# Four-layer graph attention network over 4096 nodes with packed neighbour lists

A Trainium2 kernel in Tile, and a series of changes to it. Each change is traced through the code, then its result is given.

Each layer handles 32 row tiles of 128 nodes: a `RowTile` gathers its neighbours' projected rows from `vals` in two halves, forms masked softmax weights on ScalarE and VectorE, and accumulates the weighted sum by matmuls in PSUM. A `Projection` turns each finished row tile `y` into its row of the next layer's `vals` and `e`, in the steps transpose, copy, multiply, row, edge and store. In layers 2 and 3 the last 3 and 1 blocks of four row tiles are computed densely by the generator `whole_rows`, whose units are interleaved with the gathered tiles by `whole`. The scheduler adds all semaphores from the reads and writes in code order, and a pool slot passes on only after every access of its earlier tile. `Layer.close` overlaps the end of one layer with the first loads and first half tiles of the next. A layer 3 row tile takes two banks of `ptwo[0]` or `ptwo[1]`, and `whole_rows` takes four of `pfour`. The Trainium skill ("PSUM — Partial Sum Buffer") gives each partition eight 2 KiB banks, one per `bank` tile, so these pools have two, two and four slots.

## The inputs

The reference program's inputs, by name, type and shape:

~~~text
x: float32 [4096, 256]
adj: int32 [4096, 4096]
L0_gnn_W: float32 [256, 256]
L0_gnn_a_src: float32 [4, 64]
L0_gnn_a_dst: float32 [4, 64]
L1_gnn_W: float32 [4, 256, 64]
L1_gnn_a: float32 [4, 128, 1]
L2_gnn_W1: float32 [256, 256]
L2_gnn_b1: float32 [256]
L2_gnn_W2: float32 [256, 256]
L2_gnn_b2: float32 [256]
L2_gnn_W3: float32 [256, 256]
L2_gnn_b3: float32 [256]
L2_gnn_a: float32 [2, 256]
L3_gnn_W: float32 [256, 256]
L3_gnn_a: float32 [512, 1]
L3_gnn_fc_W: float32 [512, 256]
~~~

## The kernel

This version passes the check below. Parts that the changes do not touch are left out, as marked.

~~~python
from contextlib import ExitStack
import concourse.bass as bass
import concourse.tile as tile
from concourse import mybir
from concourse.masks import make_identity
from concourse._compat import with_exitstack
F32 = mybir.dt.float32
F16 = mybir.dt.float16
BF16 = mybir.dt.bfloat16
FP8 = mybir.dt.float8e4
I32 = mybir.dt.int32
I8 = mybir.dt.int8
U8 = mybir.dt.uint8
AF = mybir.ActivationFunctionType
ALU = mybir.AluOpType
AX = mybir.AxisListType
PSUM = bass.MemoryType.PSUM
DRAM = bass.MemoryType.DRAM
P = 128
N = 4096
F = 256
NT = N // P
KT = F // P
BT = 4
W = BT * P
NB = NT // BT
JG = 8
NEG_SLOPE = 0.2
SLOPE = 1.0 - NEG_SLOPE
EPS = 1e-5
BANK = 512
SHIFT = 40.0
ONE = 56.0
H4, D4 = 4, 64
C4 = D4 + 1
VW = 2 * C4 * 3
NG = 13
NP = NG + 1
CAP = NG * P
HALF = NP // 2
LEAD = 6
MIX = 17
FRONT = 6
NODES = tuple(MIX * P if t < FRONT else N for t in range(NG))
MC = P + 4
EDGE = 64.0
HEADS = (4, 4, 2, 2)
WIDTH = (65, 65, 129, 257)
VALS = tuple(h * w for h, w in zip(HEADS, WIDTH))
LOGS = (3, 3, 2, 1)
EXPS = (1, 1, 0, 0)
TERMS = tuple(a + b for a, b in zip(LOGS, EXPS))
ROW = tuple(v + 2 * t for v, t in zip(VALS, TERMS))
KEXP = 10.0
WHOLE = (0, 0, 3, 1)
LEAST = 2.0611536224385579e-09
# ... lines 57 to 77 left out
WINDOW = windows()
assert all(a >= FRONT for (m, j), (a, _) in WINDOW.items() if j >= MIX)
WMAX = max(n for _, n in WINDOW.values()) * P
def to_tiles(ap):
    return ap.rearrange("(t p) f -> p t f", p=P)
@with_exitstack
def kernel_body(ctx: ExitStack, tc: tile.TileContext, ins: dict, out: bass.AP):
    nc = tc.nc
    const = ctx.enter_context(tc.tile_pool(name="const", bufs=1))
    dram = ctx.enter_context(tc.tile_pool(name="xs", bufs=1, space=DRAM))
    ident = const.tile([P, P], F32, name="ident")
    make_identity(nc, ident)
    shared = {
        "ident": ident,
        "idx": const.tile([P, NT, NG], I32, name="idx"),
        "flag": const.tile([1, 1], I32, name="flag"),
        "shift1": const.tile([P, 1], F32, name="shift1"),
        "shift2": const.tile([P, 1], F32, name="shift2"),
        "shift3": const.tile([4, 4], F32, name="shift3"),
        "zero": const.tile([4, 4], F32, name="zero"),
        "maskC": dram.tile([NT, P, NP, P], U8, name="maskC"),
        "maskW": dram.tile([NB, P, NT, BT, MC], U8, name="maskW"),
        "d": [const.tile([P, NT, TERMS[n]], F32, name=f"d{n}") if WHOLE[n] else None for n in range(4)],
        "v": [dram.tile([N, ROW[n]], F32, name=f"vals{n}") for n in range(4)],
        "e": [dram.tile([NT, TERMS[n], P], F32, name=f"edge{n}") for n in range(4)],
        "x": [None] + [dram.tile([N, F], F32, name=f"xp{n}") for n in (1, 2, 3)],
# ... lines 104 to 116 left out
def load_vec(nc, col, vec):
    with nc.allow_non_contiguous_dma(reason="a short vector onto the partitions"):
        nc.sync.dma_start(out=col, in_=vec.rearrange("(p o) -> p o", o=1))
class Program:
    def __init__(self, tc, ctx, ins, out, shared):
        self.tc, self.nc, self.ins, self.out, self.shared = tc, tc.nc, ins, out, shared
        self.ctx = ctx
# ... lines 124 to 133 left out
    def pool(self, name, bufs, **kw):
        return self.ctx.enter_context(self.tc.tile_pool(name=name, bufs=bufs, **kw))
    @staticmethod
    def bank(pool):
        return pool.tile([P, BANK], F32, name="bank")
    def weights(self, n):
        nc, ins, H = self.nc, self.ins, HEADS[n]
        V = F if n < 3 else 2 * F
        wext = self.wpool.tile([P, KT, 2 * F + 4 * H4], F32, name="wext")
        ablks, nats, brow = [], [], None
        if n < 2:
            nc.sync.dma_start(out=wext[:, :, :F], in_=to_tiles(ins[f"W{n}T"]))
            for k, a in enumerate(("src", "dst")):
                ablk = self.small.tile([P, KT, H4], F32, name=f"ablk{k}")
# ... lines 148 to 154 left out
        elif n == 2:
            nc.sync.dma_start(out=wext[:, :, :F], in_=to_tiles(ins["W23T"]))
            for k in range(2):
                ablk = self.small.tile([P, KT, 2], F32, name=f"ablk{k}")
# ... lines 159 to 163 left out
            brow = self.small.tile([1, F + 3 * H], F32, name="brow")
            nc.sync.dma_start(out=brow[:, :F], in_=ins["b23"].rearrange("(o f) -> o f", o=1))
            ones = self.small.tile([1, P], F32, name="ones")
            nc.vector.memset(ones, 1.0)
            self.ones = ones
        else:
            fc = to_tiles(ins["fc3"])
            for k in range(2):
                nc.sync.dma_start(out=wext[:, :, k * F:(k + 1) * F], in_=fc[:, k * KT:(k + 1) * KT, :])
                ablk = self.small.tile([P, KT, 1], F32, name=f"ablk{k}")
                for q in range(KT):
                    load_vec(nc, ablk[:, q, 0:1], ins["a3"][(k * KT + q) * P:(k * KT + q + 1) * P])
                ablks.append(ablk)
                nats.append(ins["W3T"])
        T = TERMS[n]
        def scaled(dst, src, k):
            nc.vector.tensor_scalar(dst[:, k * T:(k + 1) * T], src, SLOPE, None, op0=ALU.mult)
            if k == 1:
                nc.vector.tensor_scalar(dst[:, 2 * T:3 * T], src, NEG_SLOPE, None, op0=ALU.mult)
                if n == 3:
                    nc.vector.tensor_scalar(dst[:, 3 * T:4 * T], src, -NEG_SLOPE, None, op0=ALU.mult)
        for k in range(2):
            nat = self.io.tile([P, KT, F], F32, name="nat")
            nc.sync.dma_start(out=nat, in_=to_tiles(nats[k]))
            for m in range(KT):
                pw = self.bank(self.banks)
                for q in range(KT):
                    nc.tensor.matmul(pw[:, :T], nat[:, q, m * P:(m + 1) * P], ablks[k][:, q, :],
                                     start=(q == 0), stop=(q == KT - 1))
                scaled(wext[:, m, V:], pw[:, :T], k)
            if n == 2:
                bcol = self.small.tile([P, KT], F32, name=f"bcol{k}")
                for q in range(KT):
                    load_vec(nc, bcol[:, q:q + 1], ins["b21" if k == 0 else "b22"][q * P:(q + 1) * P])
                pb = self.bank(self.banks)
                for q in range(KT):
                    nc.tensor.matmul(pb[:1, :T], bcol[:, q:q + 1], ablks[k][:, q, :],
                                     start=(q == 0), stop=(q == KT - 1))
                scaled(brow[:, V:], pb[:1, :T], k)
        return wext, brow
    def lists(self, ctx):
        tc, nc, ins, shared = self.tc, self.nc, self.ins, self.shared
        def pool(name, bufs):
            return ctx.enter_context(tc.tile_pool(name=name, bufs=bufs))
        cst, rawp, mkp, ohp = pool("icst", 1), pool("raw", 4), pool("imk", 2), pool("oh", 8)
        wk, cmp_ = pool("iwk", 2), pool("cm", 3)
        iotaI = wk.tile([P, WMAX], I32, name="iotaI", bufs=1)
        nc.gpsimd.iota(iotaI, pattern=[[1, WMAX]], base=1, channel_multiplier=0)
        iota = cst.tile([P, WMAX], F16, name="iota")
        nc.vector.tensor_copy(iota, iotaI)
        node = cst.tile([P, NT], I32, name="node")
        nc.gpsimd.iota(node, pattern=[[P, NT]], base=0, channel_multiplier=1)
        dig = cst.tile([P, NT, 4], FP8, name="dig")
        nc.vector.memset(dig, 0.0)
        for k, sh in enumerate((8, 4, 0)):
            d = cst.tile([P, NT], I32, name=f"d{k}")
            nc.vector.tensor_scalar(d, node, sh, 15, op0=ALU.logical_shift_right, op1=ALU.bitwise_and)
            nc.vector.tensor_copy(dig[:, :, k], d, saturate=False)
        digw = dig.rearrange("p j c -> p (j c)").bitcast(I32)
        ones = cst.tile([P, P], BF16, name="ones")
        nc.vector.memset(ones, 1.0)
        tri = cst.tile([P, P], BF16, name="tri")
        nc.gpsimd.affine_select(out=tri, in_=ones, pattern=[[1, P]], compare_op=ALU.is_gt, fill=0.0,
                                base=0, channel_multiplier=-1)
        bt = cst.tile([P, BT, NT], BF16, name="bt")
        tot = cst.tile([P, BT], BF16, name="tot")
        nc.gpsimd.affine_select(out=tot, in_=ones[:, :BT], pattern=[[-NT, BT]], compare_op=ALU.is_ge, fill=0.0,
                                base=0, channel_multiplier=1)
        nc.gpsimd.affine_select(out=tot, in_=tot, pattern=[[NT, BT]], compare_op=ALU.is_ge, fill=0.0,
# ... lines 233 to 240 left out
        lo = cst.tile([P, NT, NT], F16, name="lo")
        wid = cst.tile([P, NT, NT], F16, name="wid")
# ... lines 243 to 257 left out
        total = cst.tile([P, NT], F32, name="total")
        bad = cst.tile([P, BT, NT], F32, name="bad")
        nc.vector.memset(bad, 0.0)
        class Block:
            def __init__(self, blk):
                self.blk = blk
                self.mk = mkp.tile([P, NT, BT, MC], U8, name="mk")
                self.red = wk.tile([P, BT, NT], F32, name="red")
            def prepare(self, part):
# ... lines 267 to 270 left out
                for q in range(q0, q1, 2):
                    raw = rawp.tile([P, 2, W], I32, name="raw")
# ... lines 273 to 282 left out
            def places(self):
# ... lines 284 to 286 left out
                hit = wk.tile([P, BT, NT], BF16, name="hit")
# ... lines 288 to 292 left out
                totals = wk.tile([P, P], BF16, name="totals")
# ... lines 294 to 300 left out
                self.place = wk.tile([P, BT, NT], F32, name="place")
# ... lines 302 to 306 left out
                for col in (wid[:, ms, :], None):
                    off = wk.tile([P, BT, NT], F32, name="off")
# ... lines 309 to 313 left out
                self.num = wk.tile([P, BT, NG, 4], F32, name="num")
            def pack(self, it):
                m, mk = self.blk * BT + it, self.mk
                cm = cmp_.tile([P, NP, P], U8, name="cm")
# ... lines 318 to 325 left out
                for j in order:
                    a, n = WINDOW[m, j]
                    oh = ohp.tile([P, WMAX], BF16, name="oh")
# ... lines 329 to 345 left out
                t = wk.tile([P, NG], F32, name="t")
# ... lines 347 to 363 left out
        col = wk.tile([P, 2], F32, name="col", bufs=1)
# ... lines 365 to 370 left out
        worst = wk.tile([1, 1], F32, name="worst", bufs=1)
        nc.vector.tensor_reduce(worst, pf[:1, :P], AX.X, ALU.max)
        nc.vector.tensor_copy(shared["flag"], worst)
    def run(self):
        ins, nc = self.ins, self.nc
        w0 = self.weights(0)
        layer = Layer(self, 0)
        with ExitStack() as ctx:
            lists = self.lists(ctx)
            xin = ctx.enter_context(self.tc.tile_pool(name="xin", bufs=4))
            line = []
            for m in range(NT + 5):
                if m < BT or (m % BT == 0 and m < (LEAD + 1) * BT):
                    next(lists)
                if m < NT:
                    x = xin.tile([P, F], F32, name="x")
                    nc.sync.dma_start(out=x, in_=ins["x"][m * P:(m + 1) * P, :])
                    line.append(Projection(self, 0, w0, x, m, (self.ptwo[0], self.ptwo[1], self.pfour)))
                for k, step in enumerate(Projection.STEPS):
                    if 0 <= m - k < NT:
                        step(line[m - k])
            for m in range(NT):
                layer.part(m, 0)
                if m + LEAD < NT:
                    next(lists)
                layer.part(m, 1)
            for _ in lists:
                pass
        self.g1 = self.pool("g1", 14)
        self.bk, self.vp, self.dp = self.pool("bk", 1), self.pool("vp", 6), self.pool("dp", 8)
        self.mwp = self.pool("mwp", 2)
        for n in (1, 2, 3):
            following = Layer(self, n)
            layer.close(following)
            following.steps()
            layer = following
        layer.close(None)
class Projection:
    def __init__(self, prog, n, weights, x, m, banks=None):
        self.prog, self.n, self.weights, self.x, self.m = prog, n, weights, x, m
        self.nc, self.shared = prog.nc, prog.shared
        self.banks = banks or (prog.banks,) * 3
    def transpose(self):
        self.pt = self.prog.bank(self.banks[0])
        for k in range(KT):
            self.nc.tensor.transpose(self.pt[:, k * P:(k + 1) * P], self.x[:, k * P:(k + 1) * P],
                                     self.shared["ident"])
    def copy(self):
        self.xT = self.prog.io.tile([P, KT, P], F32, name="xT")
        self.nc.scalar.copy(self.xT, self.pt[:, :F].rearrange("p (k i) -> p k i", k=KT))
    def multiply(self):
        nc, n, H, T = self.nc, self.n, HEADS[self.n], TERMS[self.n]
        wext, brow = self.weights
        def product(c0, c1):
            pp = self.prog.bank(self.banks[1])
            for k in range(KT):
                nc.tensor.matmul(pp[:, :c1 - c0], self.xT[:, k, :], wext[:, k, c0:c1],
                                 start=(k == 0), stop=(k == KT - 1 and brow is None))
            if brow is not None:
                nc.tensor.matmul(pp[:, :c1 - c0], self.prog.ones, brow, start=False, stop=True)
            return pp
        if n < 3:
            self.prods = [(product(0, F + 2 * T + H), 0, H)]
        else:
            self.prods = [(product(0, F), 0, 1), (product(F, 2 * F + 2 * T + H), 1, 2)]
    def row(self):
        nc, n, sh = self.nc, self.n, self.shared
        H, D, T, A, m = HEADS[n], WIDTH[n] - 1, TERMS[n], LOGS[n], self.m
        row = self.prog.io.tile([P, ROW[n]], F32, name="row")
        vals = row[:, :VALS[n]].rearrange("p (h c) -> p h c", h=H)
        self.terms = row[:, VALS[n]:].rearrange("p (k t) -> p k t", k=2)
        sc = self.prods[-1][0][:, F:]
        nc.scalar.activation(vals[:, :, D:], sc[:, 2 * T:2 * T + H].rearrange("p (h o) -> p h o", o=1), AF.Exp)
        st = sc[:, :2 * T].rearrange("p (k t) -> p k t", k=2)
        nc.vector.tensor_copy(self.terms[:, :, :A], st[:, :, :A])
        if WHOLE[n]:
            nc.vector.tensor_copy(sh["d"][n][:, m, :], st[:, 1, :])
        if EXPS[n]:
            nc.scalar.activation(self.terms[:, :, A:], st[:, :, A:], AF.Exp, bias=sh["shift1"])
        for pp, h0, h1 in self.prods:
            nc.vector.tensor_tensor(vals[:, h0:h1, :D], pp[:, :F].rearrange("p (h c) -> p h c", h=h1 - h0),
                                    vals[:, h0:h1, D:].to_broadcast([P, h1 - h0, D]), op=ALU.mult)
        nc.sync.dma_start(out=sh["v"][n][m * P:(m + 1) * P, :], in_=row)
    def edge(self):
        self.pe = self.prog.bank(self.banks[2])
        self.nc.tensor.transpose(self.pe[:TERMS[self.n], :P], self.terms[:, 0, :], self.shared["ident"])
    def store(self):
        n, nc, T = self.n, self.nc, TERMS[self.n]
        erow = self.prog.io.tile([4, P], F32, name="erow")
        shift = self.shared["shift3"] if n < 3 else self.shared["zero"]
        nc.scalar.activation(erow[:T, :], self.pe[:T, :P], AF.Identity, bias=shift[:T, LOGS[n]:LOGS[n] + 1])
        nc.sync.dma_start(out=self.shared["e"][n][self.m], in_=erow[:T, :])
    STEPS = (transpose, copy, multiply, row, edge, store)
    def all(self):
        for step in self.STEPS:
            step(self)
class RowTile:
    def __init__(self, layer, m):
        self.layer, self.m = layer, m
        self.slots = {}
        self.accs = None
    def place(self, pos):
        L, n = self.layer, self.layer.n
        per = 1 if n == 3 else 2
        s = pos // per
        if s not in self.slots:
            pool = L.prog.g1 if n == 3 and pos >= HALF else L.prog.g0
            self.slots[s] = pool.tile([P, 2 * ROW[0]], F32, name="G")
        c = (pos % per) * ROW[n]
        return self.slots[s][:, c:c + ROW[n]]
    def load(self, half):
        L, m, n = self.layer, self.m, self.layer.n
        prog, nc, sh = L.prog, L.nc, L.shared
        if half == 0:
            self.S = prog.ld.tile([P, H4, P], F32, name="S")
            nc.sync.dma_start(out=self.S[:, :TERMS[n]], in_=sh["e"][n][m].partition_broadcast(P))
            self.mk = prog.ld.tile([P, NP, P], U8, name="mk")
            nc.sync.dma_start(out=self.mk, in_=sh["maskC"][m])
        else:
            self.y = L.load_x(m)
        for pos in range(HALF * half, HALF * (half + 1)):
            if pos == FRONT:
                nc.sync.dma_start(out=self.place(pos), in_=sh["v"][n][m * P:(m + 1) * P, :])
                continue
            t = pos - (pos > FRONT)
            nc.gpsimd.indirect_dma_start(
                out=self.place(pos), out_offset=None, in_=sh["v"][n][:NODES[t], :],
                in_offset=bass.IndirectOffsetOnAxis(ap=sh["idx"][:, m, t:t + 1], axis=0))
    def half(self, half):
        L, n, nc = self.layer, self.layer.n, self.layer.nc
        prog, sh, S = L.prog, L.shared, self.S
        H, Wd, V, T, A = HEADS[n], WIDTH[n], VALS[n], TERMS[n], LOGS[n]
        if self.accs is None:
            pool = prog.ptwo[1 if n == 3 and self.m % 2 else 0]
            self.accs = [prog.bank(pool) for _ in range(2 if n == 3 else 1)]
        accs = self.accs
        G = [self.place(half * HALF + k) for k in range(HALF)]
        mh = self.mk[:, half * HALF:(half + 1) * HALF, :]
        w = [prog.wp.tile([P, HALF, P], F32, name="w") for _ in range(H)]
        def d(k, h):
            return G[k][:, V + T + h:V + T + h + 1]
        if n == 3:
            for k in range(HALF):
                nc.scalar.activation(w[0][:, k, :], S[:, 0, :], AF.Relu, bias=d(k, 0))
            nc.scalar.activation(w[1], w[0], AF.Exp, scale=-1.0)
            nc.vector.tensor_tensor(w[1], w[1], mh, op=ALU.mult)
            nc.scalar.activation(w[0], w[0], AF.Exp, bias=sh["shift2"])
            nc.vector.tensor_tensor(w[0], w[0], mh, op=ALU.mult)
            heads = (1, 0)
        else:
            for h in range(A, T):
                for k in range(HALF):
                    nc.vector.tensor_scalar(w[h][:, k, :], S[:, h, :], d(k, h), LEAST, op0=ALU.mult, op1=ALU.max)
                nc.vector.tensor_tensor(w[h], w[h], mh, op=ALU.mult)
            for h in range(A):
                for k in range(HALF):
                    nc.scalar.activation(w[h][:, k, :], S[:, h, :], AF.Exp, bias=d(k, h))
                nc.vector.scalar_tensor_tensor(w[h], w[h], LEAST, mh, op0=ALU.max, op1=ALU.mult)
            heads = list(range(A, H)) + list(range(A))
        for h in heads:
            for k in range(HALF):
                pos = half * HALF + k
                how = dict(start=pos == 0 and (n == 3 or h == heads[0]), stop=pos == NP - 1, skip_group_check=True)
                v = G[k][:, h * Wd:(h + 1) * Wd]
                if n < 2:
                    nc.tensor.matmul(accs[0][:Wd, h * P:(h + 1) * P], v, w[h][:, k, :], **how)
                else:
                    a = accs[h][:, :Wd] if n == 3 else accs[0][:, h * Wd:(h + 1) * Wd]
                    nc.tensor.matmul(a, w[h][:, k, :], v, **how)
    def copy(self):
        L = self.layer
        if L.n < 2:
            self.aT = L.prog.ep.tile([C4, H4, P], F32, name="aT")
            L.nc.scalar.copy(self.aT, self.accs[0][:C4, :].rearrange("p (h i) -> p h i", h=H4))
    def back(self):
        L = self.layer
        if L.n >= 2:
            return
        acc = L.prog.bank(L.prog.ptwo[1])
        for h in range(H4):
            L.nc.tensor.transpose(acc[:, h * C4:(h + 1) * C4], self.aT[:, h, :], L.shared["ident"][:C4, :C4])
        self.accs = [acc]
    def finish(self):
        z = self.layer.positive(self.accs[0]) if self.layer.n == 3 else None
        self.layer.finish(self.m, self.accs[-1], self.y, z)
class Layer:
    def __init__(self, prog, n):
        self.prog, self.n, self.nc, self.shared = prog, n, prog.nc, prog.shared
        self.count = NT - WHOLE[n] * BT
        self.tiles = {}
        self.loaded = set()
        self.units = self.whole_rows()
        self.total = WHOLE[n] * NT * (1 if n < 3 else 2)
        self.used = 0
        self.nxt = self.proj = self.stored = None
        self.ready = []
        self.step = 0
    def tile(self, m):
        if m not in self.tiles:
            self.tiles[m] = RowTile(self, m)
        return self.tiles[m]
    def load(self, m, half):
        if m < self.count and (m, half) not in self.loaded:
            self.loaded.add((m, half))
            self.tile(m).load(half)
    def set_banks(self):
        self.prog.banks = self.prog.ptwo[1] if self.n in (0, 2) else self.prog.pfour
    def projection(self, m):
        if self.n == 3 or m < 0:
            return None
        self.set_banks()
        return Projection(self.prog, self.n + 1, self.nxt, self.tiles.pop(m).y, m)
    def whole(self, step):
        while self.used < self.total and self.used < self.total * (step + 1) / (2 * self.count - 6):
            next(self.units)
            self.used += 1
        if self.used == self.total:
            next(self.units, None)
    def part(self, m, part):
        if part == 0:
            if m == 2 and self.n < 3:
                self.set_banks()
                self.nxt = self.prog.weights(self.n + 1)
            for q in (m, m + 1):
                for half in range(2):
                    self.load(q, half)
        if WHOLE[self.n]:
            self.half_with_whole(m, part)
        elif part == 0:
            self.proj = self.projection(m - 2)
            if self.proj is not None:
                self.proj.transpose()
            if self.tile(m).accs is None:
                self.tile(m).half(0)
            if self.stored is not None:
                self.stored.store()
                self.stored = None
            if self.proj is not None:
                self.proj.copy()
            if m >= 1:
                self.tile(m - 1).copy()
            if self.proj is not None:
                self.proj.multiply()
            if m >= 1:
                self.tile(m - 1).back()
        else:
            self.tile(m).half(1)
            if self.proj is not None:
                self.proj.row()
            if m >= 1:
                self.tile(m - 1).finish()
            if self.proj is not None:
                self.proj.edge()
                self.stored = self.proj
    def half_with_whole(self, m, part):
        proj = None
        self.step = 2 * m + part
        if self.ready and self.ready[0][0] < self.step:
            _, y, row = self.ready.pop(0)
            self.set_banks()
            proj = Projection(self.prog, self.n + 1, self.nxt, y, row)
            proj.transpose()
        if part == 1 or self.tile(m).accs is None:
            self.tile(m).half(part)
        if self.stored is not None:
            self.stored.store()
            self.stored = None
        if proj is not None:
            proj.copy()
            proj.multiply()
        if part == 1 and m >= 1:
            self.tile(m - 1).finish()
            self.ended(self.tile(m - 1).y, m - 1)
        self.whole(2 * m + part)
        if proj is not None:
            proj.row()
            proj.edge()
            self.stored = proj
    def ended(self, y, m):
        if self.n < 3:
            self.ready.append((self.step + 1, y, m))
    def steps(self):
        for m in range(self.count):
            for part in range(2):
                self.part(m, part)
    def close(self, following):
        last = self.count - 1
        if self.stored is not None:
            self.stored.store()
        for entry in [e for e in self.ready if e[2] < MIX]:
            self.ready.remove(entry)
            self.set_banks()
            Projection(self.prog, self.n + 1, self.nxt, *entry[1:]).all()
        if following is not None:
            following.load(0, 0)
        if WHOLE[self.n]:
            for _ in self.units:
                pass
            self.tile(last).finish()
            self.ended(self.tile(last).y, last)
            if following is not None:
                following.tile(0).half(0)
            for _, y, m in self.ready:
                Projection(self.prog, self.n + 1, self.nxt, y, m).all()
        else:
            proj = self.projection(last - 1)
            proj.transpose()
            following.tile(0).half(0)
            proj.copy()
            self.tile(last).copy()
            proj.multiply()
            self.tile(last).back()
            proj.row()
            self.tile(last).finish()
            proj.edge()
            proj.store()
            self.projection(last).all()
        if following is not None:
            for m in (1, 2):
                following.load(m, 0)
            following.tile(1).half(0)
            following.load(3, 0)
    def whole_rows(self):
        n, nc, prog, sh = self.n, self.nc, self.prog, self.shared
        H, Wd, T = HEADS[n], WIDTH[n], TERMS[n]
        groups = [range(H)] if n < 3 else [(0,), (1,)]
        for blk in range(NB - WHOLE[n], NB):
            tiles = range(blk * BT, (blk + 1) * BT)
            S = prog.bk.tile([P, T, BT, P], F32, name="Sw")
# ... lines 700 to 702 left out
            for heads in groups:
                accs = [prog.bank(prog.pfour) for _ in range(BT)]
                c0, c1 = heads[0] * Wd, (heads[-1] + 1) * Wd
                vs, mws = {}, {}
                def fetch(j):
                    if j >= NT:
                        return
                    if j % JG == 0:
                        mws[j] = prog.mwp.tile([P, JG, BT, MC], U8, name="mw")
                        nc.sync.dma_start(out=mws[j], in_=sh["maskW"][blk, :, j:j + JG])
                    vs[j] = prog.vp.tile([P, c1 - c0], F32, name="vw")
                    nc.sync.dma_start(out=vs[j], in_=sh["v"][n][j * P:(j + 1) * P, c0:c1])
                for j in range(4):
                    fetch(j)
                for j in range(NT):
                    fetch(j + 4)
                    mj = mws[j - j % JG][:, j % JG, :, :P]
                    v = vs.pop(j)
                    for h in heads:
                        p = prog.dp.tile([P, BT, P], F32, name="pw")
                        d = sh["d"][n][:, j, h if n < 3 else 0:h + 1 if n < 3 else 1]
                        if n < 3:
                            nc.scalar.activation(p, S[:, h], AF.Exp, bias=d)
                            nc.vector.scalar_tensor_tensor(p, p, LEAST, mj, op0=ALU.max, op1=ALU.mult)
                        else:
                            nc.scalar.activation(p, S[:, 0], AF.Relu, bias=d)
                            if h == 0:
                                nc.scalar.activation(p, p, AF.Exp, bias=sh["shift2"])
                            else:
                                nc.scalar.activation(p, p, AF.Exp, scale=-1.0)
                            nc.vector.tensor_tensor(p, p, mj, op=ALU.mult)
                        c = h * Wd - c0
                        for it in range(BT):
                            nc.tensor.matmul(accs[it][:, c:c + Wd], p[:, it, :], v[:, c:c + Wd],
                                             start=(j == 0 and h == heads[0]), stop=(j == NT - 1),
                                             skip_group_check=True)
                    yield
                if n == 3 and heads[0] == 0:
                    for it in range(BT):
                        zs[it] = self.positive(accs[it], whole=True)
            for it, m in enumerate(tiles):
                y = self.load_x(m)
                self.finish(m, accs[it], y, zs[it])
                self.ended(y, m)
    def load_x(self, m):
        y = self.prog.ld.tile([P, F], F32, name="y", bufs=6)
        src = self.prog.ins["x"] if self.n == 0 else self.shared["x"][self.n]
        self.nc.sync.dma_start(out=y, in_=src[m * P:(m + 1) * P, :])
        return y
    def norm(self, y):
        nc, ep = self.nc, self.prog.ep
        st = ep.tile([P, 6], F32, name="st")
        nc.vector.bn_stats(st, y)
        mv = ep.tile([P, 2], F32, name="mv")
        nc.vector.bn_aggr(mv, st)
        v = ep.tile([P, 1], F32, name="v")
        nc.vector.tensor_scalar(v, mv[:, 1:2], EPS, None, op0=ALU.add)
        b = ep.tile([P, 1], I32, name="b")
# ... lines 761 to 763 left out
        u = ep.tile([P, 1], F32, name="u")
# ... lines 765 to 769 left out
    def positive(self, acc, whole=False):
        nc, D, Wd = self.nc, WIDTH[3] - 1, WIDTH[3]
        rec = self.prog.ep.tile([P, 1], F32, name="recp")
        nc.vector.reciprocal(rec, acc[:, D:Wd])
        pool = self.prog.bk if whole else self.prog.ep
        z = pool.tile([P, F], F32, name="zw", bufs=BT) if whole else pool.tile([P, F], F32, name="z")
        nc.scalar.activation(z, acc[:, :D], AF.Copy, scale=rec)
        return z
    def finish(self, m, acc, y, z):
        n, nc, ep = self.n, self.nc, self.prog.ep
        H, Wd, V = HEADS[n], WIDTH[n], VALS[n]
        D = Wd - 1
        rec = ep.tile([P, H4], F32, name="rec")
        if n < 3:
            z = ep.tile([P, F], F32, name="z")
            a = acc[:, :V].rearrange("p (h c) -> p h c", h=H)
            r = rec[:, :H].rearrange("p (h o) -> p h o", o=1)
            nc.vector.reciprocal(r, a[:, :, D:])
            nc.vector.tensor_tensor(z.rearrange("p (h c) -> p h c", h=H), a[:, :, :D],
                                    r.to_broadcast([P, H, D]), op=ALU.mult)
            nc.vector.tensor_tensor(y, y, z, op=ALU.add)
        else:
            nc.vector.reciprocal(rec[:, 0:1], acc[:, D:Wd])
            nc.vector.tensor_scalar(rec[:, 0:1], rec[:, 0:1], -1.0, None, op0=ALU.mult)
            nc.vector.scalar_tensor_tensor(z, acc[:, :D], rec[:, 0:1], z, op0=ALU.mult, op1=ALU.add)
            e = ep.tile([P, F], F32, name="e")
            nc.vector.tensor_scalar(e, z, 0.0, None, op0=ALU.min)
            nc.scalar.activation(e, e, AF.Exp)
            nc.vector.scalar_tensor_tensor(y, z, 0.0, y, op0=ALU.max, op1=ALU.add)
            nc.vector.scalar_tensor_tensor(y, e, -1.0, y, op0=ALU.add, op1=ALU.add)
        self.norm(y)
        dst = self.prog.out if n == 3 else self.shared["x"][n + 1]
        nc.sync.dma_start(out=dst[m * P:(m + 1) * P, :], in_=y)
@with_exitstack
def dense_layers(ctx: ExitStack, tc: tile.TileContext, ins: dict, out: bass.AP, ident):
    nc = tc.nc
    const = ctx.enter_context(tc.tile_pool(name="dconst", bufs=1))
    wpool = ctx.enter_context(tc.tile_pool(name="w", bufs=2))
    once = ctx.enter_context(tc.tile_pool(name="once", bufs=1))
    srows = ctx.enter_context(tc.tile_pool(name="srows", bufs=5))
    small = ctx.enter_context(tc.tile_pool(name="small", bufs=1))
    node = ctx.enter_context(tc.tile_pool(name="node", bufs=2))
    vpool = ctx.enter_context(tc.tile_pool(name="v", bufs=1))
    mkpool = ctx.enter_context(tc.tile_pool(name="mk", bufs=6))
    work = ctx.enter_context(tc.tile_pool(name="work", bufs=3))
    mpool = ctx.enter_context(tc.tile_pool(name="m", bufs=3))
    xio = ctx.enter_context(tc.tile_pool(name="xio", bufs=2))
    dram = ctx.enter_context(tc.tile_pool(name="dxs", bufs=1, space=DRAM))
    pacc = ctx.enter_context(tc.tile_pool(name="pacc", bufs=6, space=PSUM))
    pmisc = ctx.enter_context(tc.tile_pool(name="pmisc", bufs=2, space=PSUM))
    ones = const.tile([1, P], F32, name="ones")
    nc.vector.memset(ones, 1.0)
    mhalf = const.tile([P, BT], F32, name="mhalf")
    nc.vector.memset(mhalf, -0.5)
    maskD = dram.tile([NB, P, NT, W], U8, name="maskD")
    xD = [None] + [dram.tile([N, F], F32, name=f"x{n}") for n in (1, 2, 3)]
    sD = [dram.tile([NB, 16, P], F32, name=f"s{n}") for n in range(4)]
    vD = [None, dram.tile([H4, P, NT, VW], BF16, name="v1"),
          dram.tile([2, P, 16, 258], F32, name="v2"), dram.tile([4, P, 16, F + 1], F32, name="v3")]
    def psum_misc():
        return pmisc.tile([P, BANK], F32, name="pm")
    def load_vec(col, vec):
        with nc.allow_non_contiguous_dma(reason="a short vector onto the partitions"):
            nc.sync.dma_start(out=col, in_=vec.rearrange("(p o) -> p o", o=1))
    def score_weights(wext, c0, nat, ablk, ncol):
        w = work.tile([P, KT, F], F32, name="work")
        nc.sync.dma_start(out=w, in_=to_tiles(nat))
        for m in range(KT):
            pw = psum_misc()
            for k in range(KT):
                nc.tensor.matmul(pw[:, :ncol], w[:, k, m * P:(m + 1) * P], ablk[:, k, :],
                                 start=(k == 0), stop=(k == KT - 1))
            nc.vector.tensor_copy(wext[:, m, c0:c0 + ncol], pw[:, :ncol])
    def weights_heads4(wT, nat, src, dst):
        wext = wpool.tile([P, KT, F + 8], F32, name="wext")
        nc.sync.dma_start(out=wext[:, :, :F], in_=to_tiles(wT))
        ablk = small.tile([P, KT, 2 * H4], F32, name="ablk")
# ... lines 847 to 853 left out
    def weights0():
        return weights_heads4(ins["W0T"], ins["W0"], lambda h: ins["a0s"][h], lambda h: ins["a0d"][h])
    def weights1():
        a = ins["a1"]
        return weights_heads4(ins["W1T"], ins["W1"], lambda h: a[h, :64], lambda h: a[h, 64:])
    def weights2():
        H = 2
        wext = wpool.tile([P, KT, F + 8], F32, name="wext")
        nc.sync.dma_start(out=wext[:, :, :F], in_=to_tiles(ins["W23T"]))
        brow = small.tile([1, F + 2 * H], F32, name="brow")
        nc.sync.dma_start(out=brow[:, :F], in_=ins["b23"].rearrange("(o f) -> o f", o=1))
        for n, (w, b) in enumerate((("W21", "b21"), ("W22", "b22"))):
            ablk = small.tile([P, KT, H], F32, name=f"ablk2_{n}")
# ... lines 867 to 870 left out
            bcol = small.tile([P, KT], F32, name=f"bcol_{n}")
# ... lines 872 to 879 left out
    def weights3():
        wext = once.tile([P, KT, 2 * F + 2], F32, name="wext3")
# ... lines 882 to 884 left out
        ablk = small.tile([P, KT, 2], F32, name="ablk3")
# ... lines 886 to 890 left out
    class Nodes:
        def __init__(self, n, weights):
            self.n = n
            self.H = (4, 4, 2, 1)[n]
            self.wext, self.brow = weights
            H = self.H
            self.d = node.tile([P, NT, 4], F32, name="d")
            self.e = node.tile([P, NT, 4], F32, name="e")
            self.g = node.tile([P, NT, 4], F32, name="g")
            if n == 0:
                self.home()
        def home(self):
            n = self.n
            if n < 2:
                self.v = [vpool.tile([P, NT, VW], BF16, name=f"v{h}") for h in range(H4)]
            elif n == 2:
                self.v = [vpool.tile([P, 16, 258], F32, name=f"v{t}") for t in range(2)]
            else:
                self.v = [vpool.tile([P, 16, F + 1], F32, name=f"v{t}") for t in (2, 3, 0, 1)]
# ... lines 910 to 918 left out
        def project(self, x, blk):
            n, H = self.n, self.H
            stay = n == 0 or blk == NB - 1
            sblk = xio.tile([P, 4, BT], F32, name="sblk")
            for it in range(BT):
# ... lines 924 to 927 left out
                xT = xio.tile([P, KT, P], F32, name="xT")
                nc.scalar.copy(xT, pt[:, :F].rearrange("p (k i) -> p k i", k=KT))
                def product(c0, c1):
                    pp = psum_misc()
                    for k in range(KT):
                        nc.tensor.matmul(pp[:, :c1 - c0], xT[:, k, :], self.wext[:, k, c0:c1],
                                         start=(k == 0), stop=(k == KT - 1 and self.brow is None))
                    if self.brow is not None:
                        nc.tensor.matmul(pp[:, :c1 - c0], ones, self.brow, start=False, stop=True)
                    return pp
# ... lines 938 to 941 left out
                elif n == 2:
# ... lines 943 to 945 left out
                    dst = self.v[t][:, jt, :] if stay else xio.tile([P, 258], F32, name="st")
# ... lines 947 to 951 left out
                else:
                    t, jt = divmod(j, 16)
                    for sign in range(2):
# ... lines 955 to 959 left out
                        dst = self.v[tt][:, jt, :] if stay else xio.tile([P, F + 1], F32, name="st")
# ... lines 961 to 978 left out
            srow = xio.tile([16, P], F32, name="srow")
            nc.vector.tensor_copy(srow[:rows, :], ps[:rows, :P])
            nc.sync.dma_start(out=sD[n][blk, :rows, :], in_=srow[:rows, :])
        def cshift(self, slope):
            key = f"c{'p' if slope > 0 else 'n'}"
            if not hasattr(tc, "_gat_" + key):
                c = const.tile([P, 1], F32, name=key)
                nc.vector.memset(c, -SHIFT * SLOPE if slope > 0 else SHIFT * SLOPE)
                setattr(tc, "_gat_" + key, c)
            return getattr(tc, "_gat_" + key)
        def terms(self, s, d, sblk, j, it):
            n, H = self.n, self.H
            if n < 2:
# ... lines 992 to 999 left out
        def split(self, pp, j, stay):
            V = xio.tile([P, H4, 2, C4], F32, name="V")
# ... lines 1002 to 1007 left out
            parts = xio.tile([P, H4, 3, 2 * C4], BF16, name="parts")
# ... lines 1009 to 1015 left out
            else:
                st = xio.tile([P, H4, VW], BF16, name="st")
                nc.scalar.copy(st.rearrange("p h (c a) -> p h a c", a=3), parts)
                nc.sync.dma_start(out=vD[self.n][:, :, j, :].rearrange("h p c -> p h c"), in_=st)
    def masks(n, blk):
        tiles = []
        for g in range(NT // JG):
            mk = mkpool.tile([P, JG, W], U8, name="mk")
            js = slice(g * JG, (g + 1) * JG)
            if n == 0:
                for q in range(0, JG, 2):
                    raw = work.tile([P, 2, W], I32, name="work")
# ... lines 1028 to 1034 left out
    def words(ap):
        return ap.rearrange("p j i -> p (j i)").bitcast(I32)
    def rows_everywhere(n, blk, H):
        rows = []
        for h in range(H):
            sb = srows.tile([P, W], F32, name="sb")
            src = sD[n][blk, h * BT:(h + 1) * BT, :].rearrange("k p -> (k p)")
            nc.sync.dma_start(out=sb, in_=src.partition_broadcast(P))
            rows.append(sb)
        return rows
    def load_rows(n, blk):
        y = xio.tile([P, BT, F], F32, name="y")
        src = ins["x"] if n == 0 else xD[n]
        nc.sync.dma_start(out=y, in_=to_tiles(src[blk * W:(blk + 1) * W, :]))
        return y
    def norm(y):
        mv = xio.tile([P, BT, 2], F32, name="mv")
        for it in range(BT):
            st = xio.tile([P, 6], F32, name="bst")
            nc.vector.bn_stats(st, y[:, it, :])
            nc.vector.bn_aggr(mv[:, it, :], st)
        rstd = xio.tile([P, BT], F32, name="rstd")
# ... lines 1057 to 1061 left out
    def attend_bits(nodes, blk, h, mk, sb, y):
        accs = [pacc.tile([P, BANK], F32, name="acc") for _ in range(BT)]
        v = nodes.v[h]
        for j0 in range(0, NT, 2):
            sg = work.tile([P, 2, W], I8, name="sg")
# ... lines 1067 to 1075 left out
            m = mpool.tile([P, 2, 2, W], U8, name="mm")
# ... lines 1077 to 1087 left out
        r = xio.tile([P, BT, 2, C4], F32, name="r")
        t = xio.tile([P, BT, C4], F32, name="t")
# ... lines 1090 to 1094 left out
        rec = xio.tile([P, BT], F32, name="rec")
# ... lines 1096 to 1099 left out
    def attend_weights(nodes, blk, v, mk, sb):
# ... lines 1101 to 1103 left out
        accs = [pacc.tile([P, BANK], F32, name="acc") for _ in range(-(-BT // per))]
        for j in range(NT):
            if j % 2 == 0:
                pair = work.tile([P, 2, W], F32, name="work")
# ... lines 1108 to 1119 left out
        rec = xio.tile([P, BT], F32, name="rec")
# ... lines 1121 to 1125 left out
    def layer(nodes, following):
        n = nodes.n
        nxt = following() if following is not None else None
        for blk in range(NB):
# ... lines 1130 to 1142 left out
            else:
                hp = once.tile([P, BT, F], F32, name="hp")
# ... lines 1145 to 1149 left out
                for it in range(BT):
# ... lines 1151 to 1153 left out
                    e = once.tile([P, F], F32, name="el")
# ... lines 1155 to 1174 left out
def kernel(**inputs):
# ... lines 1176 to 1204 left out
    for name, v in laid.items():
        v = _np.ascontiguousarray(v)
        arrays[f"in_{name}_dram"] = v
        ins[name] = nc.dram_tensor(f"in_{name}_dram", v.shape, _mybir.dt.from_np(v.dtype),
                                   kind="ExternalInput").ap()
    out = nc.dram_tensor("out_0_dram", (N, F), F32, kind="ExternalOutput").ap()
# ... lines 1211 to 1215 left out
~~~

## The check

Each version is built for the chip and then run in the instruction-level simulator with its race detector on. The run must end, and the outputs must be finite and agree with the reference within bounds. A version can fail by a data race (a PSUM bank conflict among them), a semaphore race, a deadlock, NaN or inf, wrong values, a read of memory that it has not written, or a refusal by the build. The simulator fills memory that was never written with NaN and refuses most reads of bytes that still belong to an earlier tile. Tile gives a tile its slot at its first write; tiles of one tag take their slots in the order in which the code first writes them, while other ready work may be reordered; a deadlock over slots is found when the kernel is built.

## Change 1, to the kernel above

~~~diff
--- before.py
+++ after.py
@@ -397,7 +397,7 @@
             for _ in lists:
                 pass
         self.g1 = self.pool("g1", 14)
-        self.bk, self.vp, self.dp = self.pool("bk", 1), self.pool("vp", 6), self.pool("dp", 8)
+        self.bk, self.vp, self.dp = self.pool("bk", 1), self.pool("vp", 6), self.pool("dp", 6)
         self.mwp = self.pool("mwp", 2)
         for n in (1, 2, 3):
             following = Layer(self, n)
@@ -594,9 +594,6 @@
             for q in (m, m + 1):
                 for half in range(2):
                     self.load(q, half)
-        if WHOLE[self.n]:
-            self.half_with_whole(m, part)
-        elif part == 0:
             self.proj = self.projection(m - 2)
             if self.proj is not None:
                 self.proj.transpose()
~~~

The change cuts the `dp` pool from 8 to 6 buffers and removes the branch in `Layer.part` to `half_with_whole`, so every layer follows the `projection(m - 2)` schedule. Two things are to be checked: whether every row of layer 2, `last - 1` included, is projected before layer 3 reads it, and whether the `y` tiles held in `ready` during `close` fit the six slots of `load_x`.

In layer 2 `count` is 32 − 3·4 = 20, so `last` is 19. With the branch gone, `else` pairs with `if part == 0`, and step `m` projects row tile `m - 2`; the last step reaches 17. `ended` is called by `whole_rows` for 20 to 31 and by `close` for 19. `proj = self.projection(last - 1)` stands under the `else` of `if WHOLE[self.n]`, which layer 2 does not enter. Row tile 18 is finished but never projected.

`ready` grows to thirteen `y` tiles against six slots. The transposes of row tile 20 need only its finished `y` and a `ptwo[1]` bank, so they can run while a later load waits, and each projection frees a slot. This place holds.

Rows 2304 to 2431 of `vals3` therefore stay unwritten. `following.load(0, 0)` gathers below row 2176 and misses them. Layer 3's `load(0, 1)` gathers lists 6 to 12 over all 4096 rows, where the assert on `WINDOW` puts tiles from `MIX` up, and takes in the NaN fill. `load(18, 0)` would later copy those rows outright.

Verdict: it produces NaN or inf.

Result: the version produced NaN or inf.

~~~text
NonfiniteError: vals3_78 has 19608 nan elements, 29.6875% of the runs that the gather moves
~~~

## Change 2, to the kernel above

~~~diff
--- before.py
+++ after.py
@@ -397,7 +397,7 @@
             for _ in lists:
                 pass
         self.g1 = self.pool("g1", 14)
-        self.bk, self.vp, self.dp = self.pool("bk", 1), self.pool("vp", 6), self.pool("dp", 8)
+        self.bk, self.vp, self.dp = self.pool("bk", 1), self.pool("vp", 6), self.pool("dp", 6)
         self.mwp = self.pool("mwp", 2)
         for n in (1, 2, 3):
             following = Layer(self, n)
@@ -563,8 +563,6 @@
         self.total = WHOLE[n] * NT * (1 if n < 3 else 2)
         self.used = 0
         self.nxt = self.proj = self.stored = None
-        self.ready = []
-        self.step = 0
     def tile(self, m):
         if m not in self.tiles:
             self.tiles[m] = RowTile(self, m)
@@ -581,7 +579,7 @@
         self.set_banks()
         return Projection(self.prog, self.n + 1, self.nxt, self.tiles.pop(m).y, m)
     def whole(self, step):
-        while self.used < self.total and self.used < self.total * (step + 1) / (2 * self.count - 6):
+        while self.used < self.total and self.used < self.total * (step + 1) / (2 * self.count - 4):
             next(self.units)
             self.used += 1
         if self.used == self.total:
@@ -594,9 +592,6 @@
             for q in (m, m + 1):
                 for half in range(2):
                     self.load(q, half)
-        if WHOLE[self.n]:
-            self.half_with_whole(m, part)
-        elif part == 0:
             self.proj = self.projection(m - 2)
             if self.proj is not None:
                 self.proj.transpose()
@@ -613,6 +608,7 @@
                 self.proj.multiply()
             if m >= 1:
                 self.tile(m - 1).back()
+            self.whole(2 * m)
         else:
             self.tile(m).half(1)
             if self.proj is not None:
@@ -657,35 +653,31 @@
         last = self.count - 1
         if self.stored is not None:
             self.stored.store()
-        for entry in [e for e in self.ready if e[2] < MIX]:
-            self.ready.remove(entry)
-            self.set_banks()
-            Projection(self.prog, self.n + 1, self.nxt, *entry[1:]).all()
+        proj = self.projection(last - 1)
+        if proj is not None:
+            proj.transpose()
         if following is not None:
             following.load(0, 0)
-        if WHOLE[self.n]:
-            for _ in self.units:
-                pass
-            self.tile(last).finish()
-            self.ended(self.tile(last).y, last)
-            if following is not None:
+            if self.n < 2:
                 following.tile(0).half(0)
-            for _, y, m in self.ready:
-                Projection(self.prog, self.n + 1, self.nxt, y, m).all()
-        else:
-            proj = self.projection(last - 1)
-            proj.transpose()
+        if proj is not None:
+            proj.copy()
+        self.tile(last).copy()
+        if proj is not None:
+            proj.multiply()
+        self.tile(last).back()
+        if proj is not None:
+            proj.row()
+        self.tile(last).finish()
+        if self.n == 2:
             following.tile(0).half(0)
-            proj.copy()
-            self.tile(last).copy()
-            proj.multiply()
-            self.tile(last).back()
-            proj.row()
-            self.tile(last).finish()
+        if proj is not None:
             proj.edge()
             proj.store()
+        for _ in self.units:
+            pass
+        if following is not None:
             self.projection(last).all()
-        if following is not None:
             for m in (1, 2):
                 following.load(m, 0)
             following.tile(1).half(0)
@@ -743,7 +735,9 @@
             for it, m in enumerate(tiles):
                 y = self.load_x(m)
                 self.finish(m, accs[it], y, zs[it])
-                self.ended(y, m)
+                if n < 3:
+                    prog.banks = prog.ptwo[1]
+                    Projection(prog, n + 1, self.nxt, y, m).all()
     def load_x(self, m):
         y = self.prog.ld.tile([P, F], F32, name="y", bufs=6)
         src = self.prog.ins["x"] if self.n == 0 else self.shared["x"][self.n]
~~~

The change shrinks `dp` to 6, drops `ready`, calls `whole` in part 0 only, at a new pace, and projects whole rows inside `whole_rows`, with `close` rearranged. Two things are to be checked: whether no call still reaches `ended` or `half_with_whole`, and whether a `Projection` inside `whole_rows` can obtain `ptwo[1]` banks while `self.proj` is between `multiply` and `row`.

`part` no longer names `half_with_whole`, and the `self.ended` calls in `close` and `whole_rows` are gone. The definitions remain, but only the uncalled `half_with_whole` calls `ended`, so the missing `ready` and `step` are never touched.

Layer 2 has 96 units, 32 per block, and the 33rd `next` finishes row tiles 20 to 23 and projects them. `whole(10)` stops at 30 units; `whole(12)`, at m = 6, aims at 96·13/36 = 34.7 and crosses. There `self.proj` is row tile 4, after `multiply`: its two product banks fill `ptwo[1]`, which has two slots. Only `row` reads them, and that call stands in part 1.

Every read of row tile 4's value columns writes its `row` tile. Tiles of that tag are first written in code order, so it must follow the `row` of tile 20. That one needs tile 20's products, hence its `pt`, hence a `ptwo[1]` bank, and both are held by row tile 4. The circle closes: row 4 waits for row 20, which waits for row 4's banks. The build deadlocks.

Verdict: it deadlocks.

Result: the version deadlocked.

~~~text
DeadlockException: Deadlock detected!
Tile y_23631 (needed by I-23632, InstDMACopy from kernel.py::744) is waiting for a slot of tag 'y' (without tag= or offset=, a tile's tag is its name) of pool 'ld' (bufs=6); all of that tag's slots are held by y_22869, y_23118, y_23377, y_23478, y_23529, y_23580.
Tile bank_23506 (needed by I-23507, InstMatmult from kernel.py::416) is waiting for a slot of tag 'bank' (without tag= or offset=, a tile's tag is its name) of pool 'ptwo1' (bufs=2); all of that tag's slots are held by bank_23444, bank_23447.
Tile z_24799 (needed by I-24801, InstTensorTensor from kernel.py::782) is waiting for a slot of tag 'z' (without tag= or offset=, a tile's tag is its name) of pool 'ep' (bufs=2); all of that tag's slots are held by z_23634, z_24550.
[cut]
~~~

## Change 3, to the kernel above

~~~diff
--- before.py
+++ after.py
@@ -397,7 +397,7 @@
             for _ in lists:
                 pass
         self.g1 = self.pool("g1", 14)
-        self.bk, self.vp, self.dp = self.pool("bk", 1), self.pool("vp", 6), self.pool("dp", 8)
+        self.bk, self.vp, self.dp = self.pool("bk", 1), self.pool("vp", 6), self.pool("dp", 6)
         self.mwp = self.pool("mwp", 2)
         for n in (1, 2, 3):
             following = Layer(self, n)
@@ -657,10 +657,6 @@
         last = self.count - 1
         if self.stored is not None:
             self.stored.store()
-        for entry in [e for e in self.ready if e[2] < MIX]:
-            self.ready.remove(entry)
-            self.set_banks()
-            Projection(self.prog, self.n + 1, self.nxt, *entry[1:]).all()
         if following is not None:
             following.load(0, 0)
         if WHOLE[self.n]:
~~~

The change cuts the `dp` pool from 8 to 6 buffers and removes the loop in `close` that projects the entries of `ready` below `MIX` before `following.load(0, 0)`. Two things are to be checked: whether every row tile below `MIX` is in `vals3` before layer 3's first gathers read it, and whether six `pw` slots cover the tiles that `whole_rows` needs live at once.

`half_with_whole` pops at most one entry of `ready` per step, while gathered tiles push one every second step and whole blocks push four at steps 11, 22 and 33. After step 33 the list is 15, 28, 29, 30, 31. Steps 35 to 39 pop 15, 28, 29, 30 and 31 and push 16, 17 and 18. `close` thus begins with 16, 17, 18 unprojected, and 16 is below `MIX` = 17.

`following.load(0, 0)` now comes next. Its six gathers read `sh["v"][n][:NODES[t], :]`, rows 0 to 2175, and row tile 16 is rows 2048 to 2175. The projection that writes them stands in the later loop `for _, y, m in self.ready`. Dependencies follow code order, so that write waits for the gathers, which fetch the NaN fill for row tile 0's neighbours there.

The second place holds: each `pw` tile is read by four matmuls that need no later `pw` tile, so six slots drain in turn. The fault is the early read of `vals3`.

Verdict: it produces NaN or inf.

Result: the version produced NaN or inf.

~~~text
NonfiniteError: vals3_78 has 9288 nan elements, 14.0625% of the runs that the gather moves
~~~

## Change 4, to the kernel above

~~~diff
--- before.py
+++ after.py
@@ -397,7 +397,7 @@
             for _ in lists:
                 pass
         self.g1 = self.pool("g1", 14)
-        self.bk, self.vp, self.dp = self.pool("bk", 1), self.pool("vp", 6), self.pool("dp", 8)
+        self.bk, self.vp, self.dp = self.pool("bk", 1), self.pool("vp", 6), self.pool("dp", 6)
         self.mwp = self.pool("mwp", 2)
         for n in (1, 2, 3):
             following = Layer(self, n)
@@ -581,7 +581,7 @@
         self.set_banks()
         return Projection(self.prog, self.n + 1, self.nxt, self.tiles.pop(m).y, m)
     def whole(self, step):
-        while self.used < self.total and self.used < self.total * (step + 1) / (2 * self.count - 6):
+        while self.used < self.total and self.used < self.total * (step + 1) / (2 * self.count - 4):
             next(self.units)
             self.used += 1
         if self.used == self.total:
@@ -594,9 +594,6 @@
             for q in (m, m + 1):
                 for half in range(2):
                     self.load(q, half)
-        if WHOLE[self.n]:
-            self.half_with_whole(m, part)
-        elif part == 0:
             self.proj = self.projection(m - 2)
             if self.proj is not None:
                 self.proj.transpose()
@@ -613,6 +610,7 @@
                 self.proj.multiply()
             if m >= 1:
                 self.tile(m - 1).back()
+            self.whole(2 * m)
         else:
             self.tile(m).half(1)
             if self.proj is not None:
@@ -622,33 +620,7 @@
             if self.proj is not None:
                 self.proj.edge()
                 self.stored = self.proj
-    def half_with_whole(self, m, part):
-        proj = None
-        self.step = 2 * m + part
-        if self.ready and self.ready[0][0] < self.step:
-            _, y, row = self.ready.pop(0)
-            self.set_banks()
-            proj = Projection(self.prog, self.n + 1, self.nxt, y, row)
-            proj.transpose()
-        if part == 1 or self.tile(m).accs is None:
-            self.tile(m).half(part)
-        if self.stored is not None:
-            self.stored.store()
-            self.stored = None
-        if proj is not None:
-            proj.copy()
-            proj.multiply()
-        if part == 1 and m >= 1:
-            self.tile(m - 1).finish()
-            self.ended(self.tile(m - 1).y, m - 1)
-        self.whole(2 * m + part)
-        if proj is not None:
-            proj.row()
-            proj.edge()
-            self.stored = proj
-    def ended(self, y, m):
-        if self.n < 3:
-            self.ready.append((self.step + 1, y, m))
+            self.whole(2 * m + 1)
     def steps(self):
         for m in range(self.count):
             for part in range(2):
@@ -657,35 +629,31 @@
         last = self.count - 1
         if self.stored is not None:
             self.stored.store()
-        for entry in [e for e in self.ready if e[2] < MIX]:
-            self.ready.remove(entry)
-            self.set_banks()
-            Projection(self.prog, self.n + 1, self.nxt, *entry[1:]).all()
+        proj = self.projection(last - 1)
+        if proj is not None:
+            proj.transpose()
         if following is not None:
             following.load(0, 0)
-        if WHOLE[self.n]:
-            for _ in self.units:
-                pass
-            self.tile(last).finish()
-            self.ended(self.tile(last).y, last)
-            if following is not None:
+            if self.n < 2:
                 following.tile(0).half(0)
-            for _, y, m in self.ready:
-                Projection(self.prog, self.n + 1, self.nxt, y, m).all()
-        else:
-            proj = self.projection(last - 1)
-            proj.transpose()
+        if proj is not None:
+            proj.copy()
+        self.tile(last).copy()
+        if proj is not None:
+            proj.multiply()
+        self.tile(last).back()
+        if proj is not None:
+            proj.row()
+        self.tile(last).finish()
+        if self.n == 2:
             following.tile(0).half(0)
-            proj.copy()
-            self.tile(last).copy()
-            proj.multiply()
-            self.tile(last).back()
-            proj.row()
-            self.tile(last).finish()
+        if proj is not None:
             proj.edge()
             proj.store()
+        for _ in self.units:
+            pass
+        if following is not None:
             self.projection(last).all()
-        if following is not None:
             for m in (1, 2):
                 following.load(m, 0)
             following.tile(1).half(0)
@@ -743,7 +711,9 @@
             for it, m in enumerate(tiles):
                 y = self.load_x(m)
                 self.finish(m, accs[it], y, zs[it])
-                self.ended(y, m)
+                if n < 3:
+                    prog.banks = prog.ptwo[1]
+                    Projection(prog, n + 1, self.nxt, y, m).all()
     def load_x(self, m):
         y = self.prog.ld.tile([P, F], F32, name="y", bufs=6)
         src = self.prog.ins["x"] if self.n == 0 else self.shared["x"][self.n]
~~~

The change shrinks `dp` to 6, replaces `half_with_whole` and `ended` by `whole` calls in both parts at a new pace, projects whole rows inside `whole_rows`, and rearranges `close`. Two things are to be checked: whether those projections can obtain `ptwo[1]` banks while `self.proj` or `self.stored` holds some, and whether all rows below `MIX` reach `vals3` before `following.load(0, 0)`.

Layer 2 has 96 units, 32 per block; the 33rd `next` leaves the first block, finishes row tiles 20 to 23 and projects them. `whole(11)` aims at 96·12/36 = 32 and stops there. `whole(12)`, closing part 0 of m = 6, crosses at its first unit. `self.stored` was stored and cleared earlier in that part, so it holds no bank. `self.proj` is row tile 4, between `multiply` and `row`, and its two products fill both slots of `ptwo[1]`.

The transposes of row tile 20 need one of these banks. The banks are freed by row tile 4's `row`, whose `row` tile comes after that of row tile 20 in code order and so must be first written after it. Row tile 20's `row` needs its products, which need its transposes. Each waits for the other, and the build deadlocks.

The second place holds: the step at m = 19 projects row tile 17, so rows of tiles 0 to 16 are written before `following.load(0, 0)`. The last block's end, at `whole(35)`, would meet a pending `store`, but step 12 comes first.

Verdict: it deadlocks.

Result: the version deadlocked.

~~~text
DeadlockException: Deadlock detected!
Tile y_23631 (needed by I-23632, InstDMACopy from kernel.py::720) is waiting for a slot of tag 'y' (without tag= or offset=, a tile's tag is its name) of pool 'ld' (bufs=6); all of that tag's slots are held by y_22919, y_23166, y_23405, y_23478, y_23529, y_23580.
Tile bank_23506 (needed by I-23507, InstMatmult from kernel.py::416) is waiting for a slot of tag 'bank' (without tag= or offset=, a tile's tag is its name) of pool 'ptwo1' (bufs=2); all of that tag's slots are held by bank_23472, bank_23475.
Tile z_24799 (needed by I-24801, InstTensorTensor from kernel.py::758) is waiting for a slot of tag 'z' (without tag= or offset=, a tile's tag is its name) of pool 'ep' (bufs=2); all of that tag's slots are held by z_23634, z_24550.
[cut]
~~~

## Change 5, to the kernel above

~~~diff
--- before.py
+++ after.py
@@ -397,7 +397,7 @@
             for _ in lists:
                 pass
         self.g1 = self.pool("g1", 14)
-        self.bk, self.vp, self.dp = self.pool("bk", 1), self.pool("vp", 6), self.pool("dp", 8)
+        self.bk, self.vp, self.dp = self.pool("bk", 1), self.pool("vp", 6), self.pool("dp", 6)
         self.mwp = self.pool("mwp", 2)
         for n in (1, 2, 3):
             following = Layer(self, n)
~~~

The change reduces the `dp` pool, which holds the `pw` weight tiles of `whole_rows`, from 8 buffers to 6. Two things are to be checked: whether `whole_rows` never needs more than six `pw` tiles live at once, and whether each reuse of a `pw` slot waits for the `BT` matmuls that read its earlier tile.

In layer 2 each `j` of `whole_rows` makes two `pw` tiles, one per head; in layer 3 each makes one. A tile is written by ScalarE and VectorE from `S`, `d` and `mj`, then read by the `BT` = 4 matmuls with `v` and the banks in `accs`. No instruction reads two `pw` tiles, so one slot would suffice; six hold three trips of layer 2 or six of layer 3. `finish` and `Projection` take no `pw` tile, so a wait for a bank or a `y` slot between blocks needs no `pw` tile later in code order.

`p = prog.dp.tile(...)` makes a fresh tile for every head and `j`, and after its four matmuls the loop refers to it no more. The slot is released when all its accesses, these matmuls included, have finished. The seventh tile's first write, an `nc.scalar.activation`, takes its slot only after such a release, so no matmul can see overwritten weights.

At 4·128·4 = 2 KiB a tile, the pool falls from 16 to 12 KiB per partition. The values computed are the same.

Verdict: it passes the check.

Result: the version passed the check.

## Change 6, on top of change 5

~~~diff
--- before.py
+++ after.py
@@ -563,8 +563,6 @@
         self.total = WHOLE[n] * NT * (1 if n < 3 else 2)
         self.used = 0
         self.nxt = self.proj = self.stored = None
-        self.ready = []
-        self.step = 0
     def tile(self, m):
         if m not in self.tiles:
             self.tiles[m] = RowTile(self, m)
@@ -594,9 +592,6 @@
             for q in (m, m + 1):
                 for half in range(2):
                     self.load(q, half)
-        if WHOLE[self.n]:
-            self.half_with_whole(m, part)
-        elif part == 0:
             self.proj = self.projection(m - 2)
             if self.proj is not None:
                 self.proj.transpose()
@@ -613,6 +608,7 @@
                 self.proj.multiply()
             if m >= 1:
                 self.tile(m - 1).back()
+            self.whole(2 * m)
         else:
             self.tile(m).half(1)
             if self.proj is not None:
@@ -622,33 +618,7 @@
             if self.proj is not None:
                 self.proj.edge()
                 self.stored = self.proj
-    def half_with_whole(self, m, part):
-        proj = None
-        self.step = 2 * m + part
-        if self.ready and self.ready[0][0] < self.step:
-            _, y, row = self.ready.pop(0)
-            self.set_banks()
-            proj = Projection(self.prog, self.n + 1, self.nxt, y, row)
-            proj.transpose()
-        if part == 1 or self.tile(m).accs is None:
-            self.tile(m).half(part)
-        if self.stored is not None:
-            self.stored.store()
-            self.stored = None
-        if proj is not None:
-            proj.copy()
-            proj.multiply()
-        if part == 1 and m >= 1:
-            self.tile(m - 1).finish()
-            self.ended(self.tile(m - 1).y, m - 1)
-        self.whole(2 * m + part)
-        if proj is not None:
-            proj.row()
-            proj.edge()
-            self.stored = proj
-    def ended(self, y, m):
-        if self.n < 3:
-            self.ready.append((self.step + 1, y, m))
+            self.whole(2 * m + 1)
     def steps(self):
         for m in range(self.count):
             for part in range(2):
@@ -657,35 +627,31 @@
         last = self.count - 1
         if self.stored is not None:
             self.stored.store()
-        for entry in [e for e in self.ready if e[2] < MIX]:
-            self.ready.remove(entry)
-            self.set_banks()
-            Projection(self.prog, self.n + 1, self.nxt, *entry[1:]).all()
+        proj = self.projection(last - 1)
+        if proj is not None:
+            proj.transpose()
         if following is not None:
             following.load(0, 0)
-        if WHOLE[self.n]:
-            for _ in self.units:
-                pass
-            self.tile(last).finish()
-            self.ended(self.tile(last).y, last)
-            if following is not None:
+            if self.n < 2:
                 following.tile(0).half(0)
-            for _, y, m in self.ready:
-                Projection(self.prog, self.n + 1, self.nxt, y, m).all()
-        else:
-            proj = self.projection(last - 1)
-            proj.transpose()
+        if proj is not None:
+            proj.copy()
+        self.tile(last).copy()
+        if proj is not None:
+            proj.multiply()
+        self.tile(last).back()
+        if proj is not None:
+            proj.row()
+        self.tile(last).finish()
+        if self.n == 2:
             following.tile(0).half(0)
-            proj.copy()
-            self.tile(last).copy()
-            proj.multiply()
-            self.tile(last).back()
-            proj.row()
-            self.tile(last).finish()
+        if proj is not None:
             proj.edge()
             proj.store()
+        for _ in self.units:
+            pass
+        if following is not None:
             self.projection(last).all()
-        if following is not None:
             for m in (1, 2):
                 following.load(m, 0)
             following.tile(1).half(0)
@@ -743,7 +709,9 @@
             for it, m in enumerate(tiles):
                 y = self.load_x(m)
                 self.finish(m, accs[it], y, zs[it])
-                self.ended(y, m)
+                if n < 3:
+                    prog.banks = prog.ptwo[1]
+                    Projection(prog, n + 1, self.nxt, y, m).all()
     def load_x(self, m):
         y = self.prog.ld.tile([P, F], F32, name="y", bufs=6)
         src = self.prog.ins["x"] if self.n == 0 else self.shared["x"][self.n]
~~~

The change removes `ready`, `step`, `half_with_whole` and `ended`, calls `whole` at the end of both parts, projects whole rows inside `whole_rows`, and rearranges `close`. Two things are to be checked: whether `following.tile(0).half(0)` finds its `ptwo[0]` banks free in `close`, and whether projections in `whole_rows` can take `ptwo[1]` banks and `row` and `erow` slots ahead of an unfinished `self.proj` or `self.stored`.

For layers 0 and 1 the following tile takes one of two `ptwo[0]` banks, and `last` holds the other, since `copy` has read out tile `last - 1`. For layer 2 the following tile needs both, but `half(0)` stands after `self.tile(last).finish()`, so both come free. This place holds.

Layer 2 has 96 units at a pace of 2·20 − 6 = 34. `whole(10)` ends with 32 used; `whole(11)`, closing part 1 of m = 5, aims at 33.9, and its first unit projects row tiles 20 to 23. `self.stored` is then row tile 3: its `edge` bank holds one of the two `ptwo[1]` slots until `store`, which stands in the next part.

Row tile 20's `multiply` takes the other slot for its first product. That bank cannot be freed before the second product exists, because `row` scales it by the exponential taken from the second. The second needs row tile 3's slot. Row tile 3's `erow` must be first written after row tile 20's, which needs that product. The circle closes and the build deadlocks; the next crossing, step 22, lies later.

Verdict: it deadlocks.

Result: the version deadlocked.

~~~text
DeadlockException: Deadlock detected!
Tile bank_23414 (needed by I-23415, InstMatmult from kernel.py::427) is waiting for a slot of tag 'bank' (without tag= or offset=, a tile's tag is its name) of pool 'ptwo1' (bufs=2); all of that tag's slots are held by bank_23376, bank_23411.
Tile y_23660 (needed by I-23661, InstDMACopy from kernel.py::718) is waiting for a slot of tag 'y' (without tag= or offset=, a tile's tag is its name) of pool 'ld' (bufs=6); all of that tag's slots are held by y_22670, y_22935, y_23196, y_23429, y_23480, y_23531.
Tile z_24863 (needed by I-24865, InstTensorTensor from kernel.py::756) is waiting for a slot of tag 'z' (without tag= or offset=, a tile's tag is its name) of pool 'ep' (bufs=2); all of that tag's slots are held by z_24335, z_24600.
[cut]
~~~
